# A change to a kernel

A Trainium2 kernel in raw Bass. Each change is traced through the code before it is run; then its result is given, and at the end why.

## The inputs

From the reference program:

~~~python
kernel_name = 'mk_perceiver_d1_seqx_r4_7c4dc3'
~~~

The reference program's inputs, by name, type and shape:

~~~text
x: float32 [1, 128, 256]
ctx_1024: float32 [1, 12544, 256]
L0_xattn_Wq: float32 [256, 256]
L0_xattn_bq: float32 [256]
L0_xattn_Wk: float32 [256, 256]
L0_xattn_bk: float32 [256]
L0_xattn_Wv: float32 [256, 256]
L0_xattn_bv: float32 [256]
L0_attn_w_ln1: float32 [256]
L0_attn_w_ln2: float32 [256]
L0_attn_W_qkvz: float32 [256, 3072]
L0_attn_W_ba: float32 [256, 16]
L0_attn_conv_w: float32 [2048, 4]
L0_attn_dt_bias: float32 [8]
L0_attn_A_log: float32 [8]
L0_attn_gate_norm_w: float32 [128]
L0_attn_W_out: float32 [1024, 256]
L0_attn_W_router: float32 [256, 8]
L0_attn_W_gate_e: float32 [8, 256, 128]
L0_attn_W_up_e: float32 [8, 256, 128]
L0_attn_W_down_e: float32 [8, 128, 256]
L0_ffn_rw1: float32 [256, 1024]
L0_ffn_rb1: float32 [1024]
L0_ffn_rw2: float32 [1024, 8]
L0_ffn_rb2: float32 [8]
L0_ffn_W1: float32 [8, 256, 1024]
L0_ffn_b1: float32 [8, 1024]
L0_ffn_W2: float32 [8, 1024, 256]
L0_ffn_b2: float32 [8, 256]
~~~

## The kernel

This version passes the check below. Parts that the changes do not touch are left out, as marked.

~~~python
from contextlib import ExitStack
import concourse.bass as bass
from concourse import mybir
P = 128
T = 128
D = 256
DC = D // P
S = 12544
GT = 7
NG = S // P // GT
RING = 4
GK = GT * P
HALF = GK // 2
HK, HV = 4, 8
KEY, VAL = HK * P, HV * P
CONV = 2 * KEY + VAL
NCH = CONV // P
E = 8
FF = 1024
FC = FF // P
SLOTS = 4
LEVELS = 7
CHANNELS = (1, 0, 2, 3)
POOL_CHUNKS = 5
BLOCK_LEVEL = 5
V_LEVELS = (4, 5)
LN_EPS, RMS_EPS = 1e-5, 1e-6
NORM = 1.0 / 16.0
# ... lines 29 to 31 left out
ALU = mybir.AluOpType
ACT = mybir.ActivationFunctionType
AX = mybir.AxisListType.X
def columns(sizes):
    at, out = 0, {}
    for name, n in sizes:
        out[name] = (at, at + n)
        at += n
    return out, at
EARLY, EARLY_N = columns([
    ("x", D), ("ident", P), ("w_ln1", DC), ("w_ln2", DC), ("bq", DC), ("bk", DC), ("A_log", HV),
    ("wq", DC * D), ("wkT", DC * D), ("wv", DC * D),
    ("tri", P), ("strict", P), ("m0", P // 2),
    ("masks", 64 * (BLOCK_LEVEL - 1)), ("iota", E), ("ones", 1),
    ("conv_w", 4 * NCH), ("gate_norm", 1),
    ("rb1", FC), ("b1", E * FC), ("dt_bias", HV), ("rb2", E)])
EARLY_CUTS = (0, EARLY["wq"][0], EARLY["wv"][0], EARLY_N)
LATE, LATE_USED = columns([
    ("qkvz", DC * (CONV + VAL)), ("ba", DC * 2 * HV), ("out", HV * D), ("gate", DC * E * P),
    ("up", DC * E * P), ("down", E * D), ("router", DC * E), ("rw1", DC * FF), ("rw2", FC * E)])
EXPERT_N = DC * FF + FC * D
LATE_PARTS = 10
FIRST_PARTS = 5
W_SLOTS = 2
PART_N = -(-LATE_USED // LATE_PARTS)
LATE_N = PART_N * LATE_PARTS
assert NG * GK == S
assert LATE["gate"][0] <= FIRST_PARTS * PART_N
assert RING * DC * GK <= W_SLOTS * EXPERT_N
def perceiver(nc, early, late, experts, ctx, ctx_T, bv, b2, out):
    with ExitStack() as stack:
        def sb(name, cols, dt=F32, rows=P):
            return stack.enter_context(nc.sbuf_tensor(name, [rows, cols], dt))
        def sem(name):
            return stack.enter_context(nc.semaphore(name))
        E_sb = sb("early_sb", EARLY_N)
        W_sb = sb("late_sb", LATE_N + W_SLOTS * EXPERT_N)
        with ExitStack() as overlay:
            w2_hi, h_hi = [overlay.enter_context(nc.sbuf_tensor(name, [P, cols], F32R)) for name, cols in
                           (("w2_hi", 2 * FC * D), ("h_hi", 2 * FF))]
        R1 = sb("ring", RING * GT * D)
        def parts(overlay, name, cols):
            return [overlay.enter_context(nc.sbuf_tensor(f"{name}_{part}", [P, cols], F32R)) for part in ("hi", "lo")]
        with ExitStack() as overlay:
            ctxN = parts(overlay, "ctx", 2 * GT * D)
        late_slots = sb("late_slots", (SLOTS - W_SLOTS) * EXPERT_N)
        with ExitStack() as overlay:
            PT = parts(overlay, "probsT", GK)
        with ExitStack() as overlay:
            w2_lo, h_lo = [overlay.enter_context(nc.sbuf_tensor(name, [P, cols], F32R)) for name, cols in
                           (("w2_lo", 2 * FC * D), ("h_lo", 2 * FF))]
        R2 = sb("work", 8192)
        bv_sb = R2[0:1, 7296:7552]
        sixteenth = R2[0:1, 7552:7552 + P]
        gateT = R2[0:E, 7168:7168 + P]
        b2_sb = sb("b2_sb", D, rows=E)
        psum = stack.enter_context(nc.psum_tensor("psum", [P, 8, 512], F32))
        bank = [psum[:, i, :] for i in range(8)]
        def early_at(name):
            a, b = EARLY[name]
            return E_sb[:, a:b]
        def late_at(name, **kw):
            a, b = LATE[name]
            return W_sb[:, a:b].rearrange("p (c n) -> p c n", **kw)
        x = early_at("x")
        ident = early_at("ident")
        tri = early_at("tri")
        strict = early_at("strict")
        m0 = early_at("m0")
        masks = early_at("masks").rearrange("p (l c) -> p l c", c=64)
# ... lines 102 to 109 left out
        w_gate = late_at("gate", c=DC)
        w_up = late_at("up", c=DC)
        w_down = late_at("down", c=E)
        w_router = late_at("router", c=DC)
        rw1 = late_at("rw1", c=DC)
        rw2 = late_at("rw2", c=FC)
        slots = [W_sb[:, LATE_N + j * EXPERT_N:LATE_N + (j + 1) * EXPERT_N] for j in range(W_SLOTS)]
        slots += [late_slots[:, bass.ts(j, EXPERT_N)] for j in range(SLOTS - W_SLOTS)]
        ring = R1[:, :].rearrange("p (r t d) -> p r t d", r=RING, d=D)
        ringT = W_sb[:, LATE_N:LATE_N + RING * DC * GK].rearrange("p (r c k) -> p r c k", r=RING, c=DC)
        G = R2[:, 4096:4096 + D]
        probs = R2[:, 5888:5888 + GK]
        ctxNv = [part[:, :].rearrange("p (b t d) -> p b t d", b=2, d=D) for part in ctxN]
        probsT = [part[:, :].rearrange("p (t q) -> p t q", q=T) for part in PT]
        AW = R1[:, 0:2048].rearrange("p (h a t) -> p h a t", h=HV, a=2)
        DT = R1[:, 2048:3072].rearrange("p (h t) -> p h t", h=HV)
        gstrict = R1[:, 3072:4096].rearrange("p (h t) -> p h t", h=HV)
        X = R1[:, 4096:5120].rearrange("p (h t) -> p h t", h=HV)
        Y = R1[:, 5120:6144].rearrange("p (h t) -> p h t", h=HV)
# ... lines 129 to 134 left out
        core = R2[:, 7168:8192].rearrange("p (h t) -> p h t", h=HV)
# ... lines 136 to 148 left out
        QT = R2[:, 6784:7040]
        OT = R2[:, 7040:7296]
        scratch = R2[:, 7680:7936]
        hh = sb("hh", D)
        O = sb("O", D)
# ... lines 154 to 164 left out
        def s_(name, a=0, b=None):
            lo, hi = smalls[name]
            return sm[:, lo + a:(hi if b is None else lo + b)]
        names = """early_in tables_in rows_in late_in out_done
            consts_set warm_set eps_set
            late2_in wqk_in dve_chain act_chain pool_chain conv_v steps_zeroed y_free mx_done l_done out_ready y_ident
            ln_var ln_sd ln_xn ln_T ln_xT q_ready q_done g_ready g_done bv_ready
            ctx_hi ctx_lo probsT_hi scores_ready max_ready exp_done alpha_done probs_transposed probsT_lo pv_done acc_done
            o_T o_copied att_ready
            var1_done sd1_done xz_done xz_T xz_copied_dve xz_copied_act x2_copied_act ba_done ba_read u_ready ln1p_done rates_done gs_done
            proj_bank tap0_done conv_done silu_done z_done zs_done
            beta_done sq_done n2_done n2_read kn_in decay_done exp_decay dt_done gram_done aw_done vT_done bv_done
            y_init x_T x_init t_mm t_done ty_mm y_done delta_mm delta_done o_mm osq_done ms_done f_sd f_done core_dve core_act zo_done raw_v core_T coreT_done
            out_mm h_done hsd_done x2_done x2_T x2_copied_dve lg_mm th_in th_done gu_mm gact_done prod_done prod_T prodT_done
# ... lines 179 to 181 left out
        ctx_in = [sem(f"ctx_in{r}") for r in range(RING)]
        ctxT_in = [sem(f"ctxT_in{r}") for r in range(RING)]
        x_done = [sem(f"x_done{r}") for r in range(2)]
        slot_in = [sem(f"slot_in{r}") for r in range(SLOTS)]
        def half(t, c):
            return t[:, c * P:(c + 1) * P]
        def block_pairs(bs):
            return [(slice(r, r + bs), slice(r + bs, r + 2 * bs)) for r in range(0, P, 2 * bs)]
        def slot_full(i, j):
            return i * 16 + 16
        def slot_w2(j):
            return slots[j][:, DC * FF:EXPERT_N].rearrange("p (c n) -> p c n", c=FC)
        block = stack.enter_context(nc.Block())
        @block.sync
        def _(sp):
            def early_part(i, done):
                at = slice(EARLY_CUTS[i], EARLY_CUTS[i + 1])
                sp.dma_start(E_sb[:, at], early[:, at]).then_inc(s[done], 16)
            early_part(0, "early_in")
            early_part(1, "wqk_in")
            sp.dma_start(bv_sb[:, :], bv).then_inc(s["rows_in"], 16)
            sp.dma_start(b2_sb[:, :], b2).then_inc(s["rows_in"], 16)
            ctx_g = ctx.rearrange("(p g t) d -> p g (t d)", p=P, g=NG)
            R1g = R1[:, :].rearrange("p (r n) -> p r n", r=RING)
            def group(g, r):
                sp.dma_start(R1g[:, r, :], ctx_g[:, g, :]).then_inc(ctx_in[r], 16)
            def part(i, done):
                sp.dma_start(W_sb[:, bass.ts(i, PART_N)], late[i, :, :]).then_inc(s[done], 16)
            def group_T(g, r):
                sp.dma_start(ringT[:, r].rearrange("p c k -> p (c k)"), ctx_T[g, :, :]).then_inc(ctxT_in[r], 16)
            def next_T(g, r):
                sp.wait_ge(s["scores_ready"], g + 1)
                group_T(g + RING, r)
            def next_N(g, r):
                sp.wait_ge(s["ctx_lo"], g + 1)
                group(g + RING, r)
            group_T(0, 0)
            group(0, 0)
# ... lines 220 to 224 left out
            for i in range(NG - RING):
                if i + 1 < NG - RING:
                    next_T(i + 1, (i + 1) % RING)
                next_N(i, i % RING)
                if i % 2 == 0:
                    part(i // 2, "late_in")
            for i in range(FIRST_PARTS, LATE_PARTS):
                part(i, "late2_in")
            sp.wait_ge(s["scores_ready"], NG)
            for j in range(SLOTS):
                if j == W_SLOTS:
                    sp.wait_ge(s["pv_done"], NG)
                sp.dma_start(slots[j], experts[j, :, :]).then_inc(slot_in[j], 16)
            for j in range(SLOTS):
                sp.wait_ge(s["y_mm"], j + 3)
                sp.dma_start(slots[j], experts[SLOTS + j, :, :]).then_inc(slot_in[j], 16)
            sp.wait_ge(s["out_ready"], 1)
            sp.dma_start(out, O[:, :]).then_inc(s["out_done"], 16)
            sp.wait_ge(s["out_done"], 16)
        @block.gpsimd
        def _(pool):
# ... lines 246 to 254 left out
            def ctx_lo_parts(g, r):
                pool.wait_ge(s["ctx_hi"], g + 1)
                nc.gpsimd.tensor_tensor(ctxNv[1][:, r % 2], ring[:, r], ctxNv[0][:, r % 2], ALU.subtract).then_inc(s["ctx_lo"], 1)
            with pool.Fori(0, 3) as i:
                for j in range(RING):
                    ctx_lo_parts(i * RING + j, j)
            for g in range(3 * RING, NG):
                ctx_lo_parts(g, g % RING)
            pool.wait_ge(s["pv_done"], NG)
            pool.wait_ge(s["early_in"], 16)
            nc.gpsimd.tensor_copy(Y, ident.rearrange("p (a t) -> p a t", a=1).to_broadcast([P, HV, P])).then_inc(s["y_ident"], 1)
            for i in range(2):
                nc.gpsimd.memset(steps[i], 0.0).then_inc(s["steps_zeroed"], 1)
            pool.wait_ge(s["tables_in"], 16)
            pool.wait_ge(s["rates_done"], 1)
            nc.gpsimd.tensor_tensor(gstrict, strict.rearrange("p (a t) -> p a t", a=1).to_broadcast([P, HV, T]),
                                    s_("g").rearrange("p (h t) -> p h t", t=1).to_broadcast([P, HV, T]), ALU.mult).then_inc(s["gs_done"], 1)
            for b in range(2):
                pool.wait_ge(s["exp_decay"], b + 1)
                d = DT[:, 4 * b:4 * b + 4, :]
                nc.gpsimd.tensor_tensor(d, d, tri.rearrange("p (a t) -> p a t", a=1).to_broadcast([P, 4, T]), ALU.mult).then_inc(s["dt_done"], 1)
            for b in range(2):
                pool.wait_ge(s["raw_v"], b + 1)
                chunks = slice(2 * HK + 4 * b, 2 * HK + 4 * b + 4)
                for d in range(4):
# ... lines 280 to 283 left out
                    if d > 0:
                        nc.gpsimd.tensor_tensor(qkvT[:, chunks, d:T], qkvT[:, chunks, d:T], product, ALU.add)\
                            .then_inc(s["conv_v" if d == 3 else "pool_chain"], 1)
                        pool.wait_ge(s["conv_v"] if d == 3 else s["pool_chain"], b + 1 if d == 3 else 6 * b + 2 * d + 1)
            for lv in range(3, LEVELS):
                pool.wait_ge(s["ty_mm"], 2 * (lv - 2))
                nc.gpsimd.memset(steps[lv % 2], 0.0).then_inc(s["steps_zeroed"], 1)
            with pool.Fori(0, E // SLOTS) as i:
                for j in range(SLOTS):
                    e = i * SLOTS + j
                    pool.wait_ge(s["w2_hi_done"], e + 1)
                    at = slice(0, POOL_CHUNKS)
                    nc.gpsimd.tensor_tensor(w2[1][:, j % 2, at], slot_w2(j)[:, at], w2[0][:, j % 2, at], ALU.subtract).then_inc(s["w2_lo_pool"], 1)
        @block.tensor
        def _(pe):
            def keep_warm(n):
                for _ in range(n):
                    nc.tensor.matmul(bank[7][:, 0:P], warm[:, :], warm[:, :], start=True, stop=True)
            def transposes(pairs, done):
                for o, i in pairs:
                    last = nc.tensor.transpose(o, i, ident)
                last.then_inc(done, 1)
            def wide(o, lhs, rhs, n=DC):
                for c in range(n):
                    last = nc.tensor.matmul(o, lhs(c), rhs(c), start=(c == 0), stop=(c == n - 1))
                return last
# ... lines 310 to 316 left out
            pe.wait_ge(s["consts_set"], 4)
            nc.tensor.matmul(bank[3][:, 0:D], sixteenth[:, :], bv_sb[:, :], start=True, stop=True).then_inc(s["bv_ready"], 1)
            pe.wait_ge(s["ln_xT"], 1)
            for m in range(DC):
                last = wide(half(bank[5], m), lambda c: wq[:, c, m * P:(m + 1) * P], lambda c: half(xT, c))
            last.then_inc(s["q_ready"], 1)
            pe.wait_ge(s["q_done"], 2)
            for m in range(DC):
                wide(half(bank[6], m), lambda c: wkT[:, c, m * P:(m + 1) * P], lambda c: half(QT, c))
            a = EARLY["bk"][0]
            wide(bank[6][:, D:D + 1], lambda c: half(QT, c), lambda c: E_sb[:, a + c:a + c + 1]).then_inc(s["g_ready"], 1)
            def scores(g, r, filled, first=False):
                if not first:
                    pe.wait_ge(s["exp_done"], g - 1)
                pe.wait_ge(ctxT_in[r], filled)
                for hf in range(2):
                    last = wide(bank[2 * (r % 2) + hf][:, 0:HALF], lambda c: G[:, c * P:(c + 1) * P],
                                lambda c: ringT[:, r, c, hf * HALF:(hf + 1) * HALF])
                last.then_inc(s["scores_ready"], 1)
            def probs_transposes(g, first=False):
                pe.wait_ge(s["exp_done"], g + 1)
                if not first:
                    pe.wait_ge(s["probsT_lo"], g * 2)
                for q, tiles in ((0, range(0, 4)), (1, range(4, 7))):
                    transposes([(bank[4 + q][:, (t % 4) * P:(t % 4 + 1) * P], probs[:, t * P:(t + 1) * P]) for t in tiles],
                               s["probs_transposed"])
            def attend(g, r):
                pe.wait_ge(s["acc_done"], g + 1)
                pe.wait_ge(s["ctx_lo"], g + 1)
                terms = [(t, a, b) for tiles in (range(4), range(4, GT)) for a, b in ((0, 0), (1, 0), (0, 1)) for t in tiles]
                for i, (t, a, b) in enumerate(terms):
                    if i == 0:
                        pe.wait_ge(s["probsT_lo"], g * 2 + 1)
                    if i == 4 * 3:
                        pe.wait_ge(s["probsT_lo"], g * 2 + 2)
                    last = nc.tensor.matmul(bank[6 + r % 2][:, 0:D], probsT[a][:, t, :], ctxNv[b][:, r % 2, t, :],
                                            start=(i == 0), stop=(i == len(terms) - 1))
                last.then_inc(s["pv_done"], 1)
            pe.wait_ge(s["g_done"], 3)
            scores(0, 0, 16, first=True)
            scores(1, 1, 16, first=True)
            probs_transposes(0, first=True)
            with pe.Fori(0, 3) as i:
                for j in range(RING):
                    r = (j + 2) % RING
                    scores(i * RING + (j + 2), r, i * 16 + (32 if j >= 2 else 16))
                    attend(i * RING + j, j)
                    probs_transposes(i * RING + (j + 1))
            attend(NG - 2, (NG - 2) % RING)
            probs_transposes(NG - 1)
            attend(NG - 1, (NG - 1) % RING)
            pe.wait_ge(s["tables_in"], 16)
            pe.wait_ge(s["acc_done"], NG + 2)
            transposes([(half(bank[0], c), half(O, c)) for c in range(DC)], s["o_T"])
            pe.wait_ge(s["o_copied"], 1)
            wide(bank[1][:, 0:D], lambda c: half(OT, c), lambda c: wv[:, c, :]).then_inc(s["att_ready"], 1)
            keep_warm(11)
            pe.wait_ge(s["late_in"], 16 * FIRST_PARTS)
            pe.wait_ge(s["xz_done"], 1)
            transposes([(bank[5 + c][:, 0:P], half(xn, c)) for c in range(DC)], s["xz_T"])
            keep_warm(3)
            pe.wait_ge(s["xz_copied_dve"], 1)
            pe.wait_ge(s["xz_copied_act"], 1)
            wide(bank[7][:, 0:2 * HV], lambda c: half(xT, c), lambda c: w_ba[:, c, :]).then_inc(s["ba_done"], 1)
            def project(i):
                for k in range(4):
                    n = 4 * CHANNELS[i] + k
                    last = wide(bank[1 + i][:, k * P:(k + 1) * P], lambda c: w_qkvz[:, c, n * P:(n + 1) * P], lambda c: half(xT, c))
                last.then_inc(s["proj_bank"], 1)
            def project_z(b):
                wide(bank[5 + b][:, :], lambda c: half(xT, c),
                     lambda c: w_qkvz[:, c, CONV + 512 * b:CONV + 512 * (b + 1)]).then_inc(s["z_done"], 1)
            project(0)
            project(1)
# ... lines 391 to 400 left out
            pe.wait_ge(s["sq_done"], 1)
            def lengths(first):
                for c in range(first, first + HK):
                    last = nc.tensor.matmul(bank[0][:, c:c + 1], squares[:, c, :], ones[:, 0:1], start=True, stop=True)
                last.then_inc(s["n2_done"], 1)
            def gram(k, other):
                o = bank[1 + k // 2][:, (k % 2) * 256 + other * P:(k % 2) * 256 + (other + 1) * P]
                return nc.tensor.matmul(o, qkvT[:, HK + k, :], qkvT[:, HK + k if other == 0 else k, :], start=True, stop=True)
# ... lines 409 to 482 left out
            def core_transposes(b):
                pe.wait_ge(s["core_dve"], b + 1)
                pe.wait_ge(s["core_act"], b + 1)
                transposes([(bank[3 + b][:, k * P:(k + 1) * P], core[:, 4 * b + k, :]) for k in range(4)], s["core_T"])
            def project_out(heads):
                pe.wait_ge(s["coreT_done"], heads[0] // 4 + 1)
                for h in heads:
                    last = nc.tensor.matmul(bank[0][:, 0:D], coreT[:, h, :], w_out[:, h, :], start=(h == 0), stop=(h == HV - 1))
                return last
# ... lines 492 to 504 left out
            def gate_up(b, o, w):
                wide(bank[o + b][:, :], lambda c: half(xT, c), lambda c: w[:, c, 512 * b:512 * (b + 1)]).then_inc(s["gu_mm"], 1)
            def products(b):
                pe.wait_ge(s["prod_done"], 4 * b + 4)
                transposes([(bank[3 + b][:, k * P:(k + 1) * P], prod[:, 4 * b + k, :]) for k in range(4)], s["prod_T"])
            def downs(experts):
                pe.wait_ge(s["prodT_done"], experts[0] // 4 + 1)
                for e in experts:
                    last = nc.tensor.matmul(bank[0][:, 0:D], prodT[:, e, :], w_down[:, e, :], start=(e == 0), stop=(e == E - 1))
                return last
# ... lines 515 to 540 left out
            def hidden(i, j):
                w1 = slots[j][:, 0:DC * FF].rearrange("p (c n) -> p c n", c=DC)
                pe.wait_ge(slot_in[j], slot_full(i, j))
                for b in range(2):
                    for k in range(4):
                        n = 4 * b + k
                        last = wide(bank[3 + 2 * (j % 2) + b][:, k * P:(k + 1) * P], lambda c: w1[:, c, n * P:(n + 1) * P], lambda c: half(xT, c))
                    last.then_inc(s["h_mm"], 1)
            def output(i, j):
                e = i * SLOTS + j
                pe.wait_ge(s["y_free"], e + 1)
                pe.wait_ge(s["w2_lo_pool"], e + 1)
                pe.wait_ge(s["w2_lo_dve"], e + 1)
                terms = [(n, a, b) for chunks in (range(4), range(4, FC)) for a, b in ((0, 0), (1, 0), (0, 1)) for n in chunks]
                for t, (n, a, b) in enumerate(terms):
                    if t % 12 == 0:
                        pe.wait_ge(s["h_lo_done"], e * 2 + (t // 12 + 3))
                    last = nc.tensor.matmul(bank[1 + j % 2][:, 0:D], hT[a][:, j % 2, n, :], w2[b][:, j % 2, n, :],
                                            start=(t == 0), stop=(t == len(terms) - 1))
                last.then_inc(s["y_mm"], 1)
# ... lines 561 to 566 left out
            pe.wait_ge(s["gate_done"], 1)
            nc.tensor.transpose(bank[7][0:E, 0:P], s_("gate"), ident).then_inc(s["gate_T"], 1)
            pe.wait_ge(s["gateT_done"], 1)
            nc.tensor.matmul(bank[0][:, 0:D], gateT[:, :], b2_sb[:, :], start=True, stop=True).then_inc(s["b2_mm"], 1)
        @block.scalar
        def _(act):
            chain = [0]
            def link(ins):
                chain[0] += 1
                ins.then_inc(s["act_chain"], 1)
                act.wait_ge(s["act_chain"], chain[0])
# ... lines 578 to 583 left out
            nc.scalar.activation(s_("negA"), early_at("A_log"), ACT.Exp)
            act.wait_ge(s["q_ready"], 1)
            a = EARLY["bq"][0]
            for m in range(DC):
                nc.scalar.activation(QT[:, m * P:(m + 1) * P], bank[5][:, m * P:(m + 1) * P], ACT.Identity,
                                     bias=E_sb[:, a + m:a + m + 1]).then_inc(s["q_done"], 1)
            def exps(g, r, first=False):
                act.wait_ge(s["max_ready"], g + 1)
                if not first:
                    act.wait_ge(s["probs_transposed"], g * 2)
                act.wait_ge(s["acc_done"], g + 1)
                b = r % 2
                nc.scalar.activation(probs[:, :].rearrange("p (z k) -> p z k", z=2), psum[:, 2 * b:2 * b + 2, 0:HALF], ACT.Exp,
                                     bias=s_("nb", b, b + 1), accum_out=s_("rowsum", b, b + 1)).then_inc(s["exp_done"], 1)
                nc.scalar.activation(s_("al", b, b + 1), s_("M", (r + 1) % RING, (r + 1) % RING + 1), ACT.Exp, scale=-1.0,
                                     bias=s_("M", r, r + 1)).then_inc(s["alpha_done"], 1)
            def ctx_hi_parts(g, r, filled, first=False):
                act.wait_ge(ctx_in[r], filled)
                if not first:
                    act.wait_ge(s["pv_done"], g - 1)
                nc.scalar.activation(ctxNv[0][:, r % 2], ring[:, r], ACT.Copy).then_inc(s["ctx_hi"], 1)
            def probs_hi_parts(g, first=False):
                if not first:
                    act.wait_ge(s["pv_done"], g)
                for q, tiles in ((0, 4), (1, 3)):
                    act.wait_ge(s["probs_transposed"], g * 2 + (q + 1))
                    nc.scalar.activation(probsT[0][:, 4 * q:4 * q + tiles, :], bank[4 + q][:, 0:tiles * P].rearrange("p (t q) -> p t q", q=T),
                                         ACT.Copy).then_inc(s["probsT_hi"], 1)
            ctx_hi_parts(0, 0, 16, first=True)
            ctx_hi_parts(1, 1, 16, first=True)
            exps(0, 0, first=True)
            probs_hi_parts(0, first=True)
            with act.Fori(0, 3) as i:
                for j in range(RING):
                    exps(i * RING + (j + 1), (j + 1) % RING)
                    probs_hi_parts(i * RING + (j + 1))
                    ctx_hi_parts(i * RING + (j + 2), (j + 2) % RING, i * 16 + (32 if j >= 2 else 16))
            exps(NG - 1, (NG - 1) % RING)
            probs_hi_parts(NG - 1)
            act.wait_ge(s["o_T"], 1)
            nc.scalar.activation(OT[:, :], bank[0][:, 0:D], ACT.Copy).then_inc(s["o_copied"], 1)
            act.wait_ge(s["var1_done"], 1)
            nc.scalar.activation(s_("sd", 1, 2), s_("mv", 1, 2), ACT.Sqrt, bias=s_("eps", 1, 2), scale=1.0 + RMS_EPS).then_inc(s["sd1_done"], 1)
            nc.scalar.activation(s_("sd", 0, 1), s_("mv", 1, 2), ACT.Sqrt, bias=s_("eps", 0, 1)).then_inc(s["sd1_done"], 1)
            act.wait_ge(s["xz_T"], 1)
            nc.scalar.activation(half(xT, 1), bank[6][:, 0:P], ACT.Copy, scale=s_("w1p", 1, 2)).then_inc(s["xz_copied_act"], 1)
            link(nc.scalar.activation(s_("spare", 1, 2), s_("eps", 3, 4), ACT.Exp))
            act.wait_ge(s["tables_in"], 16)
            act.wait_ge(s["u_ready"], 1)
            link(nc.scalar.activation(s_("au"), s_("u"), ACT.Abs))
            link(nc.scalar.activation(s_("sp"), s_("au"), ACT.Exp, scale=-1.0))
            nc.scalar.activation(s_("au"), s_("sp"), ACT.Ln, bias=s_("eps", 3, 4)).then_inc(s["ln1p_done"], 1)
            for i in range(2):
                act.wait_ge(s["proj_bank"], i + 1)
# ... lines 638 to 645 left out
            for i in range(2):
# ... lines 647 to 651 left out
                if i == 0:
                    nc.scalar.activation(s_("beta"), s_("ba", 0, HV), ACT.Tanh, scale=0.5).then_inc(s["beta_done"], 1)
                act.wait_ge(s["proj_bank"], 3 + i)
                nc.scalar.activation(rawv[:, 4 * i:4 * i + 4, :], bank[3 + i][:, :].rearrange("p (h t) -> p h t", h=4), ACT.Copy).then_inc(s["raw_v"], 1)
            for b in range(2):
                act.wait_ge(s["x_T"], b + 1)
                nc.scalar.activation(X[:, 4 * b:4 * b + 4, :], bank[3 + b][:, :].rearrange("p (h t) -> p h t", h=4), ACT.Copy).then_inc(s["x_init"], 1)
            def silu_v(b):
                act.wait_ge(s["conv_v"], b + 1)
                at = slice(2 * HK + 4 * b, 2 * HK + 4 * b + 4)
                nc.scalar.activation(qkvT[:, at, :], qkvT[:, at, :], ACT.Silu).then_inc(s["silu_done"], 1)
            def copy_x(lv):
                act.wait_ge(s["x_T"], 2 * lv + 1)
                nc.scalar.activation(X[:, 0:4, :], bank[3][:, :].rearrange("p (h t) -> p h t", h=4), ACT.Copy).then_inc(x_done[0], 1)
            silu_v(0)
            for lv in (1, 2, 3):
# ... lines 668 to 730 left out
            with act.Fori(0, E // SLOTS) as i:
                for j in range(SLOTS):
                    e = i * SLOTS + j
                    act.wait_ge(slot_in[j], slot_full(i, j))
                    act.wait_ge(s["y_mm"], e + 1)
                    nc.scalar.activation(w2[0][:, j % 2], slot_w2(j), ACT.Copy).then_inc(s["w2_hi_done"], 1)
                    act.wait_ge(s["h_mm"], e * 2 + 1)
                    act.wait_ge(s["h_lo_done"], e * 2 + 1)
# ... lines 739 to 742 left out
                    act.wait_ge(s["h_act"], e + 1)
                    nc.scalar.activation(hT[0][:, j % 2, 0:4, :], h32[:, 0:4, :], ACT.Copy).then_inc(s["h_hi_done"], 1)
                    act.wait_ge(s["h_dve"], e + 1)
                    nc.scalar.activation(hT[0][:, j % 2, 4:8, :], h32[:, 4:8, :], ACT.Copy).then_inc(s["h_hi_done"], 1)
            act.wait_ge(s["gate_T"], 1)
            nc.scalar.activation(gateT[:, :], bank[7][0:E, 0:P], ACT.Copy).then_inc(s["gateT_done"], 1)
        @block.vector
        def _(dve):
            V = nc.vector
            chain = [0]
            def link(ins):
                chain[0] += 1
                ins.then_inc(s["dve_chain"], 1)
                dve.wait_ge(s["dve_chain"], chain[0])
            def moments(t):
                link(V.bn_stats(s_("stats"), t))
                return V.bn_aggr(s_("mv"), s_("stats"))
            V.memset(s_("marks", 0, 1), 0.0).then_inc(s["y_free"], 2)
            V.memset(s_("marks", 1, 2), 0.0).then_inc(s["y_mm"], 2)
            V.memset(s_("marks", 5, 6), 0.0).then_inc(s["h_lo_done"], 2)
            V.memset(s_("marks", 2, 3), 0.0).then_inc(s["acc_done"], 2)
            dve.wait_ge(s["early_in"], 16)
            moments(x).then_inc(s["ln_var"], 1)
            dve.wait_ge(s["ln_sd"], 1)
            link(V.reciprocal(s_("rs", 0, 1), s_("sd", 0, 1)))
            V.tensor_scalar(xn[:, :], x, s_("mv", 0, 1), s_("rs", 0, 1), ALU.subtract, ALU.mult).then_inc(s["ln_xn"], 1)
            V.tensor_scalar(s_("w1p"), early_at("w_ln1"), 1.0, None, ALU.add).then_inc(s["dve_chain"], 1)
            V.tensor_scalar(s_("w2p"), early_at("w_ln2"), 1.0, None, ALU.add).then_inc(s["dve_chain"], 1)
            chain[0] += 2
            dve.wait_ge(s["ln_T"], 1)
            V.tensor_copy(xT[:, :], bank[4][:, 0:D]).then_inc(s["ln_xT"], 1)
            dve.wait_ge(s["bv_ready"], 1)
            V.tensor_tensor(xb[:, :], bank[3][:, 0:D], x, ALU.add).then_inc(s["g_done"], 1)
            dve.wait_ge(s["g_ready"], 1)
            V.tensor_copy(s_("qb"), bank[6][:, D:D + 1]).then_inc(s["g_done"], 1)
            V.tensor_copy(G, bank[6][:, 0:D]).then_inc(s["g_done"], 1)
            dve.wait_ge(s["g_done"], 3)
            dve.wait_ge(s["consts_set"], 4)
            def maxima(g, r):
                b = r % 2
                dve.wait_ge(s["scores_ready"], g + 1)
                V.tensor_reduce(s_("mx"), psum[:, 2 * b:2 * b + 2, 0:HALF], mybir.AxisListType.XY, ALU.max).then_inc(s["mx_done"], 1)
                dve.wait_ge(s["mx_done"], g * 2 + 1)
                new = s_("M", (r + 1) % RING, (r + 1) % RING + 1)
                V.tensor_scalar(new, s_("mx"), s_("qb"), s_("M", r, r + 1), ALU.add, ALU.max).then_inc(s["mx_done"], 1)
                dve.wait_ge(s["mx_done"], g * 2 + 2)
                V.tensor_scalar(s_("nb", b, b + 1), new, -1.0, s_("qb"), ALU.mult, ALU.add).then_inc(s["max_ready"], 1)
            def accumulate(g, b):
                dve.wait_ge(s["pv_done"], g + 1)
                dve.wait_ge(s["acc_done"], g + 2)
                V.scalar_tensor_tensor(O[:, :], O[:, :], s_("al", b, b + 1), bank[6 + b][:, 0:D], ALU.mult, ALU.add).then_inc(s["acc_done"], 1)
            def sums(g, b, first=False):
                dve.wait_ge(s["exp_done"], g + 1)
                dve.wait_ge(s["alpha_done"], g + 1)
                if not first:
                    dve.wait_ge(s["l_done"], g)
                V.tensor_scalar(s_("l"), s_("l"), s_("al", b, b + 1), s_("rowsum", b, b + 1), ALU.mult, ALU.add).then_inc(s["l_done"], 1)
            def probs_lo_parts(g):
                for q, tiles in ((0, 4), (1, 3)):
                    dve.wait_ge(s["probsT_hi"], g * 2 + (q + 1))
                    V.tensor_tensor(probsT[1][:, 4 * q:4 * q + tiles, :], bank[4 + q][:, 0:tiles * P].rearrange("p (t q) -> p t q", q=T),
                                    probsT[0][:, 4 * q:4 * q + tiles, :], ALU.subtract).then_inc(s["probsT_lo"], 1)
            maxima(0, 0)
            maxima(1, 1)
            sums(0, 0, first=True)
            probs_lo_parts(0)
            with dve.Fori(0, 3) as i:
                for j in range(RING):
                    maxima(i * RING + (j + 2), (j + 2) % RING)
                    sums(i * RING + (j + 1), (j + 1) % 2)
                    accumulate(i * RING + j, j % 2)
                    probs_lo_parts(i * RING + (j + 1))
            g = NG - 1
            accumulate(g - 1, (g - 1) % 2)
            sums(g, g % 2)
            probs_lo_parts(g)
            accumulate(g, g % 2)
            dve.wait_ge(s["l_done"], NG)
            link(V.reciprocal(s_("rl"), s_("l")))
            link(V.tensor_scalar(s_("rl"), s_("rl"), NORM, None, ALU.mult))
            dve.wait_ge(s["att_ready"], 1)
            link(V.scalar_tensor_tensor(x1[:, :], bank[1][:, 0:D], s_("rl"), xb[:, :], ALU.mult, ALU.add))
            moments(x1[:, :]).then_inc(s["var1_done"], 1)
            dve.wait_ge(s["sd1_done"], 1)
            link(V.reciprocal(s_("rs", 1, 2), s_("sd", 1, 2)))
            V.tensor_scalar(xn[:, :], x1[:, :], s_("mv", 0, 1), s_("rs", 1, 2), ALU.subtract, ALU.mult).then_inc(s["xz_done"], 1)
            dve.wait_ge(s["sd1_done"], 2)
            link(V.reciprocal(s_("rs", 0, 1), s_("sd", 0, 1)))
            V.tensor_scalar(h0[:, :], x1[:, :], s_("mv", 0, 1), s_("rs", 0, 1), ALU.subtract, ALU.mult).then_inc(s["h0_done"], 1)
            dve.wait_ge(s["xz_T"], 1)
            V.tensor_scalar(half(xT, 0), bank[5][:, 0:P], s_("w1p", 0, 1), None, ALU.mult).then_inc(s["xz_copied_dve"], 1)
            dve.wait_ge(s["ba_done"], 1)
            V.tensor_copy(s_("ba"), bank[7][:, 0:2 * HV]).then_inc(s["ba_read"], 1)
            dve.wait_ge(s["ba_read"], 1)
            dve.wait_ge(s["tables_in"], 16)
            V.tensor_tensor(s_("u"), s_("ba", HV, 2 * HV), early_at("dt_bias"), ALU.add).then_inc(s["u_ready"], 1)
            dve.wait_ge(s["ln1p_done"], 1)
            link(V.scalar_tensor_tensor(s_("sp"), s_("u"), 0.0, s_("au"), ALU.max, ALU.add))
            V.scalar_tensor_tensor(s_("g"), s_("sp"), -1.0, s_("negA"), ALU.mult, ALU.mult).then_inc(s["rates_done"], 1)
            def taps(i):
                dve.wait_ge(s["tap0_done"], i + 1)
                for d in (1, 2, 3):
                    for k in range(4):
                        n = 4 * CHANNELS[i] + k
                        last = V.scalar_tensor_tensor(qkvT[:, n, d:T], bank[1 + i][:, k * P:(k + 1) * P - d], conv_w[:, n, 3 - d:4 - d],
                                                      qkvT[:, n, d:T], ALU.mult, ALU.add)
                        last.then_inc(s["conv_done" if d == 3 and k == 3 else "dve_chain"], 1)
                    chain[0] += 4 if d < 3 else 3
                    dve.wait_ge(s["dve_chain"], chain[0])
# ... lines 852 to 887 left out
                def first(t, b, z):
                    return t[:, 4 * b:4 * b + 4, :].rearrange("p h (n z w) -> p h n z w", z=2, w=bs)[:, :, :, z, :]
                def four(t):
                    return t.rearrange("p (h n w) -> p h n w", h=4, w=bs)
# ... lines 892 to 946 left out
            def gates(out, half_tanh, tanh_done, scale):
                link(V.max(s_("top"), s_("lg")))
                link(V.max_index(topi[:, :], s_("top"), s_("lg")))
                V.tensor_scalar(s_("dm", 0, 1), s_("top", 0, 1), s_("top", 1, 2), scale, ALU.subtract, ALU.mult).then_inc(s[half_tanh], 1)
                link(V.tensor_copy(s_("idf"), topi[:, :]))
                link(V.tensor_scalar(s_("e1"), early_at("iota"), s_("idf", 0, 1), None, ALU.is_equal))
                link(V.tensor_scalar(s_("e2"), early_at("iota"), s_("idf", 1, 2), None, ALU.is_equal))
                dve.wait_ge(s[tanh_done], 1)
                link(V.tensor_scalar(s_("w", 0, 1), s_("th"), 0.5, 0.5, ALU.mult, ALU.add))
                link(V.tensor_scalar(s_("w", 1, 2), s_("th"), -0.5, 0.5, ALU.mult, ALU.add))
                link(V.tensor_scalar(s_("e1"), s_("e1"), s_("w", 0, 1), None, ALU.mult))
                return V.scalar_tensor_tensor(out, s_("e2"), s_("w", 1, 2), s_("e1"), ALU.mult, ALU.add)
# ... lines 959 to 989 left out
            def add_output(i, j):
                e = i * SLOTS + j
                dve.wait_ge(s["y_mm"], e + 3)
                dve.wait_ge(s["y_free"], e + 2)
                V.scalar_tensor_tensor(O[:, :], bank[1 + j % 2][:, 0:D], sm[:, bass.ds(i * SLOTS + (gcol + j), 1)], O[:, :], ALU.mult, ALU.add)\
                    .then_inc(s["y_free"], 1)
            with dve.Fori(0, E // SLOTS) as i:
                for j in range(SLOTS):
# ... lines 998 to 1007 left out
                    for b in range(2):
                        at = slice(4 * b, 4 * b + 4)
                        dve.wait_ge(s["h_hi_done"], e * 2 + (b + 1))
                        V.tensor_tensor(hT[1][:, j % 2, at, :], h32[:, at, :], hT[0][:, j % 2, at, :], ALU.subtract).then_inc(s["h_lo_done"], 1)
                    if j > 0:
                        add_output(i, j - 1)
# ... lines 1014 to 1017 left out
def _chunks(w):
    k, n = w.shape
    return w.reshape(k // P, P, n).transpose(1, 0, 2).reshape(P, -1)
# ... lines 1021 to 1035 left out
def kernel(**inputs):
# ... lines 1037 to 1041 left out
    def rows(v):
        return np.broadcast_to(v[None, :], (P, v.shape[0]))
    def cols(v):
        return v.reshape(-1, P).T
    e = dict(c)
# ... lines 1047 to 1056 left out
    def by_input(w):
        return w.transpose(1, 0, 2).reshape(w.shape[1], -1)
    w1, w2 = a["L0_ffn_W1"], a["L0_ffn_W2"]
    experts = np.stack([np.concatenate([_chunks(w1[k]), _chunks(w2[k])], axis=1) for k in range(E)])
    late = {
        "qkvz": _chunks(a["L0_attn_W_qkvz"]), "ba": _chunks(a["L0_attn_W_ba"]), "out": _chunks(a["L0_attn_W_out"]),
        "gate": _chunks(by_input(a["L0_attn_W_gate_e"])), "up": _chunks(by_input(a["L0_attn_W_up_e"])),
        "down": a["L0_attn_W_down_e"].transpose(1, 0, 2).reshape(P, -1), "router": _chunks(a["L0_attn_W_router"]),
        "rw1": _chunks(a["L0_ffn_rw1"]), "rw2": _chunks(a["L0_ffn_rw2"]),
    }
    late = np.concatenate([late[name] for name in LATE], axis=1)
    late = np.pad(late, ((0, 0), (0, LATE_N - late.shape[1])))
    late = late.reshape(P, LATE_PARTS, PART_N).transpose(1, 0, 2)
    nc = bacc.Bacc("TRN2", target_bir_lowering=False, num_devices=1)
    ctx = a["ctx_1024"][0]
    ctx_T = ctx.reshape(P, NG, GT, DC, P).transpose(1, 4, 3, 2, 0).reshape(NG, P, DC * GK)
    arrays = {"early": early, "late": late, "experts": experts, "ctx": ctx, "ctx_T": ctx_T,
              "bv": a["L0_xattn_bv"].reshape(1, D), "b2": a["L0_ffn_b2"]}
    arrays = {f"in_{k}": np.ascontiguousarray(v) for k, v in arrays.items()}
    args = [nc.dram_tensor(k, v.shape, mybir.dt.from_np(v.dtype), kind="ExternalInput").ap() for k, v in arrays.items()]
    args.append(nc.dram_tensor("out_0", (1, T, D), F32, kind="ExternalOutput").ap().rearrange("b t d -> (b t) d"))
# ... lines 1078 to 1081 left out
~~~

## The check

Each version is built for the chip and then run in the instruction-level simulator with its race detector on. The run must end, and the outputs must be finite and agree with the reference within bounds. A version can fail by a data race, a semaphore race, a deadlock, NaN or inf, wrong values, a read of memory that it has not written, or a refusal by the build. The simulator fills memory that was never written with NaN and refuses most reads of bytes that still belong to an earlier tile.

## Change 1, to the kernel above

~~~diff
--- before.py
+++ after.py
@@ -47,7 +47,7 @@
     ("rb1", FC), ("b1", E * FC), ("dt_bias", HV), ("rb2", E)])
 EARLY_CUTS = (0, EARLY["wq"][0], EARLY["wv"][0], EARLY_N)
 LATE, LATE_USED = columns([
-    ("qkvz", DC * (CONV + VAL)), ("ba", DC * 2 * HV), ("out", HV * D), ("gate", DC * E * P),
+    ("qkvz", DC * (CONV + VAL)), ("ba", DC * 2 * HV), ("out", HV * D), ("pad", 51), ("gate", DC * E * P),
     ("up", DC * E * P), ("down", E * D), ("router", DC * E), ("rw1", DC * FF), ("rw2", FC * E)])
 EXPERT_N = DC * FF + FC * D
 LATE_PARTS = 10
@@ -56,7 +56,7 @@
 PART_N = -(-LATE_USED // LATE_PARTS)
 LATE_N = PART_N * LATE_PARTS
 assert NG * GK == S
-assert LATE["gate"][0] <= FIRST_PARTS * PART_N
+assert LATE["gate"][0] == FIRST_PARTS * PART_N
 assert RING * DC * GK <= W_SLOTS * EXPERT_N
 def perceiver(nc, early, late, experts, ctx, ctx_T, bv, b2, out):
     with ExitStack() as stack:
@@ -65,18 +65,23 @@
         def sem(name):
             return stack.enter_context(nc.semaphore(name))
         E_sb = sb("early_sb", EARLY_N)
-        W_sb = sb("late_sb", LATE_N + W_SLOTS * EXPERT_N)
+        W_sb = sb("late_sb", FIRST_PARTS * PART_N)
+        def parts(overlay, name, cols):
+            return [overlay.enter_context(nc.sbuf_tensor(f"{name}_{part}", [P, cols], F32R)) for part in ("hi", "lo")]
+        with ExitStack() as overlay:
+            ctxT = parts(overlay, "ctxT", 2 * DC * GK)
+        W2_sb = sb("late2_sb", (LATE_PARTS - FIRST_PARTS) * PART_N)
+        S_sb = sb("slots_sb", W_SLOTS * EXPERT_N)
         with ExitStack() as overlay:
             w2_hi, h_hi = [overlay.enter_context(nc.sbuf_tensor(name, [P, cols], F32R)) for name, cols in
                            (("w2_hi", 2 * FC * D), ("h_hi", 2 * FF))]
         R1 = sb("ring", RING * GT * D)
-        def parts(overlay, name, cols):
-            return [overlay.enter_context(nc.sbuf_tensor(f"{name}_{part}", [P, cols], F32R)) for part in ("hi", "lo")]
         with ExitStack() as overlay:
             ctxN = parts(overlay, "ctx", 2 * GT * D)
         late_slots = sb("late_slots", (SLOTS - W_SLOTS) * EXPERT_N)
         with ExitStack() as overlay:
             PT = parts(overlay, "probsT", GK)
+            G = parts(overlay, "G", D)
         with ExitStack() as overlay:
             w2_lo, h_lo = [overlay.enter_context(nc.sbuf_tensor(name, [P, cols], F32R)) for name, cols in
                            (("w2_lo", 2 * FC * D), ("h_lo", 2 * FF))]
@@ -92,6 +97,8 @@
             return E_sb[:, a:b]
         def late_at(name, **kw):
             a, b = LATE[name]
+            if a >= LATE["gate"][0]:
+                return W2_sb[:, a - FIRST_PARTS * PART_N:b - FIRST_PARTS * PART_N].rearrange("p (c n) -> p c n", **kw)
             return W_sb[:, a:b].rearrange("p (c n) -> p c n", **kw)
         x = early_at("x")
         ident = early_at("ident")
@@ -113,11 +120,11 @@
         w_router = late_at("router", c=DC)
         rw1 = late_at("rw1", c=DC)
         rw2 = late_at("rw2", c=FC)
-        slots = [W_sb[:, LATE_N + j * EXPERT_N:LATE_N + (j + 1) * EXPERT_N] for j in range(W_SLOTS)]
+        slots = [S_sb[:, j * EXPERT_N:(j + 1) * EXPERT_N] for j in range(W_SLOTS)]
         slots += [late_slots[:, bass.ts(j, EXPERT_N)] for j in range(SLOTS - W_SLOTS)]
         ring = R1[:, :].rearrange("p (r t d) -> p r t d", r=RING, d=D)
-        ringT = W_sb[:, LATE_N:LATE_N + RING * DC * GK].rearrange("p (r c k) -> p r c k", r=RING, c=DC)
-        G = R2[:, 4096:4096 + D]
+        ringT = S_sb[:, 0:RING * DC * GK].rearrange("p (r c k) -> p r c k", r=RING, c=DC)
+        ctxTv = [part[:, :].rearrange("p (b c k) -> p b c k", b=2, c=DC) for part in ctxT]
         probs = R2[:, 5888:5888 + GK]
         ctxNv = [part[:, :].rearrange("p (b t d) -> p b t d", b=2, d=D) for part in ctxN]
         probsT = [part[:, :].rearrange("p (t q) -> p t q", q=T) for part in PT]
@@ -169,7 +176,7 @@
             consts_set warm_set eps_set
             late2_in wqk_in dve_chain act_chain pool_chain conv_v steps_zeroed y_free mx_done l_done out_ready y_ident
             ln_var ln_sd ln_xn ln_T ln_xT q_ready q_done g_ready g_done bv_ready
-            ctx_hi ctx_lo probsT_hi scores_ready max_ready exp_done alpha_done probs_transposed probsT_lo pv_done acc_done
+            ctxT_hi ctxT_lo ctx_hi ctx_lo probsT_hi scores_ready max_ready exp_done alpha_done probs_transposed probsT_lo pv_done acc_done
             o_T o_copied att_ready
             var1_done sd1_done xz_done xz_T xz_copied_dve xz_copied_act x2_copied_act ba_done ba_read u_ready ln1p_done rates_done gs_done
             proj_bank tap0_done conv_done silu_done z_done zs_done
@@ -206,11 +213,12 @@
             def group(g, r):
                 sp.dma_start(R1g[:, r, :], ctx_g[:, g, :]).then_inc(ctx_in[r], 16)
             def part(i, done):
-                sp.dma_start(W_sb[:, bass.ts(i, PART_N)], late[i, :, :]).then_inc(s[done], 16)
+                to = W_sb[:, bass.ts(i, PART_N)] if i < FIRST_PARTS else W2_sb[:, bass.ts(i - FIRST_PARTS, PART_N)]
+                sp.dma_start(to, late[i, :, :]).then_inc(s[done], 16)
             def group_T(g, r):
                 sp.dma_start(ringT[:, r].rearrange("p c k -> p (c k)"), ctx_T[g, :, :]).then_inc(ctxT_in[r], 16)
             def next_T(g, r):
-                sp.wait_ge(s["scores_ready"], g + 1)
+                sp.wait_ge(s["ctxT_lo"], g + 1)
                 group_T(g + RING, r)
             def next_N(g, r):
                 sp.wait_ge(s["ctx_lo"], g + 1)
@@ -325,13 +333,15 @@
                 wide(half(bank[6], m), lambda c: wkT[:, c, m * P:(m + 1) * P], lambda c: half(QT, c))
             a = EARLY["bk"][0]
             wide(bank[6][:, D:D + 1], lambda c: half(QT, c), lambda c: E_sb[:, a + c:a + c + 1]).then_inc(s["g_ready"], 1)
-            def scores(g, r, filled, first=False):
+            def scores(g, r, first=False):
                 if not first:
                     pe.wait_ge(s["exp_done"], g - 1)
-                pe.wait_ge(ctxT_in[r], filled)
+                pe.wait_ge(s["ctxT_lo"], g + 1)
+                terms = [(a, b, c) for a, b in ((0, 0), (1, 0), (0, 1)) for c in range(DC)]
                 for hf in range(2):
-                    last = wide(bank[2 * (r % 2) + hf][:, 0:HALF], lambda c: G[:, c * P:(c + 1) * P],
-                                lambda c: ringT[:, r, c, hf * HALF:(hf + 1) * HALF])
+                    for i, (a, b, c) in enumerate(terms):
+                        last = nc.tensor.matmul(bank[2 * (r % 2) + hf][:, 0:HALF], G[a][:, c * P:(c + 1) * P],
+                                                ctxTv[b][:, r % 2, c, hf * HALF:(hf + 1) * HALF], start=(i == 0), stop=(i == len(terms) - 1))
                 last.then_inc(s["scores_ready"], 1)
             def probs_transposes(g, first=False):
                 pe.wait_ge(s["exp_done"], g + 1)
@@ -353,13 +363,13 @@
                                             start=(i == 0), stop=(i == len(terms) - 1))
                 last.then_inc(s["pv_done"], 1)
             pe.wait_ge(s["g_done"], 3)
-            scores(0, 0, 16, first=True)
-            scores(1, 1, 16, first=True)
+            scores(0, 0, first=True)
+            scores(1, 1, first=True)
             probs_transposes(0, first=True)
             with pe.Fori(0, 3) as i:
                 for j in range(RING):
                     r = (j + 2) % RING
-                    scores(i * RING + (j + 2), r, i * 16 + (32 if j >= 2 else 16))
+                    scores(i * RING + (j + 2), r)
                     attend(i * RING + j, j)
                     probs_transposes(i * RING + (j + 1))
             attend(NG - 2, (NG - 2) % RING)
@@ -587,9 +597,10 @@
             for m in range(DC):
                 nc.scalar.activation(QT[:, m * P:(m + 1) * P], bank[5][:, m * P:(m + 1) * P], ACT.Identity,
                                      bias=E_sb[:, a + m:a + m + 1]).then_inc(s["q_done"], 1)
-            def exps(g, r, first=False):
+            def exps(g):
+                r = g % RING
                 act.wait_ge(s["max_ready"], g + 1)
-                if not first:
+                if g > 0:
                     act.wait_ge(s["probs_transposed"], g * 2)
                 act.wait_ge(s["acc_done"], g + 1)
                 b = r % 2
@@ -597,8 +608,9 @@
                                      bias=s_("nb", b, b + 1), accum_out=s_("rowsum", b, b + 1)).then_inc(s["exp_done"], 1)
                 nc.scalar.activation(s_("al", b, b + 1), s_("M", (r + 1) % RING, (r + 1) % RING + 1), ACT.Exp, scale=-1.0,
                                      bias=s_("M", r, r + 1)).then_inc(s["alpha_done"], 1)
-            def ctx_hi_parts(g, r, filled, first=False):
-                act.wait_ge(ctx_in[r], filled)
+            def ctx_hi_parts(g, first=False):
+                r = g % RING
+                act.wait_ge(ctx_in[r], 16 * (g // RING + 1))
                 if not first:
                     act.wait_ge(s["pv_done"], g - 1)
                 nc.scalar.activation(ctxNv[0][:, r % 2], ring[:, r], ACT.Copy).then_inc(s["ctx_hi"], 1)
@@ -609,17 +621,23 @@
                     act.wait_ge(s["probs_transposed"], g * 2 + (q + 1))
                     nc.scalar.activation(probsT[0][:, 4 * q:4 * q + tiles, :], bank[4 + q][:, 0:tiles * P].rearrange("p (t q) -> p t q", q=T),
                                          ACT.Copy).then_inc(s["probsT_hi"], 1)
-            ctx_hi_parts(0, 0, 16, first=True)
-            ctx_hi_parts(1, 1, 16, first=True)
-            exps(0, 0, first=True)
-            probs_hi_parts(0, first=True)
-            with act.Fori(0, 3) as i:
-                for j in range(RING):
-                    exps(i * RING + (j + 1), (j + 1) % RING)
-                    probs_hi_parts(i * RING + (j + 1))
-                    ctx_hi_parts(i * RING + (j + 2), (j + 2) % RING, i * 16 + (32 if j >= 2 else 16))
-            exps(NG - 1, (NG - 1) % RING)
-            probs_hi_parts(NG - 1)
+            def ctxT_hi_parts(g, first=False):
+                r = g % RING
+                act.wait_ge(ctxT_in[r], 16 * (g // RING + 1))
+                if not first:
+                    act.wait_ge(s["scores_ready"], g - 1)
+                nc.scalar.activation(ctxTv[0][:, r % 2], ringT[:, r], ACT.Copy).then_inc(s["ctxT_hi"], 1)
+            ctxT_hi_parts(0, first=True)
+            ctxT_hi_parts(1, first=True)
+            ctx_hi_parts(0, first=True)
+            ctx_hi_parts(1, first=True)
+            for g in range(NG):
+                exps(g)
+                if g + 2 < NG:
+                    ctxT_hi_parts(g + 2)
+                probs_hi_parts(g, first=(g == 0))
+                if 2 <= g + 1 < NG:
+                    ctx_hi_parts(g + 1)
             act.wait_ge(s["o_T"], 1)
             nc.scalar.activation(OT[:, :], bank[0][:, 0:D], ACT.Copy).then_inc(s["o_copied"], 1)
             act.wait_ge(s["var1_done"], 1)
@@ -775,7 +793,8 @@
             V.tensor_tensor(xb[:, :], bank[3][:, 0:D], x, ALU.add).then_inc(s["g_done"], 1)
             dve.wait_ge(s["g_ready"], 1)
             V.tensor_copy(s_("qb"), bank[6][:, D:D + 1]).then_inc(s["g_done"], 1)
-            V.tensor_copy(G, bank[6][:, 0:D]).then_inc(s["g_done"], 1)
+            link(V.tensor_copy(G[0][:, :], bank[6][:, 0:D]))
+            V.tensor_tensor(G[1][:, :], bank[6][:, 0:D], G[0][:, :], ALU.subtract).then_inc(s["g_done"], 1)
             dve.wait_ge(s["g_done"], 3)
             dve.wait_ge(s["consts_set"], 4)
             def maxima(g, r):
@@ -802,21 +821,24 @@
                     dve.wait_ge(s["probsT_hi"], g * 2 + (q + 1))
                     V.tensor_tensor(probsT[1][:, 4 * q:4 * q + tiles, :], bank[4 + q][:, 0:tiles * P].rearrange("p (t q) -> p t q", q=T),
                                     probsT[0][:, 4 * q:4 * q + tiles, :], ALU.subtract).then_inc(s["probsT_lo"], 1)
+            def ctxT_lo_parts(g):
+                r = g % RING
+                dve.wait_ge(s["ctxT_hi"], g + 1)
+                V.tensor_tensor(ctxTv[1][:, r % 2], ringT[:, r], ctxTv[0][:, r % 2], ALU.subtract).then_inc(s["ctxT_lo"], 1)
+            ctxT_lo_parts(0)
+            ctxT_lo_parts(1)
             maxima(0, 0)
             maxima(1, 1)
-            sums(0, 0, first=True)
-            probs_lo_parts(0)
-            with dve.Fori(0, 3) as i:
-                for j in range(RING):
-                    maxima(i * RING + (j + 2), (j + 2) % RING)
-                    sums(i * RING + (j + 1), (j + 1) % 2)
-                    accumulate(i * RING + j, j % 2)
-                    probs_lo_parts(i * RING + (j + 1))
-            g = NG - 1
-            accumulate(g - 1, (g - 1) % 2)
-            sums(g, g % 2)
-            probs_lo_parts(g)
-            accumulate(g, g % 2)
+            for g in range(NG):
+                sums(g, g % 2, first=(g == 0))
+                if g > 0:
+                    accumulate(g - 1, (g - 1) % 2)
+                if g + 2 < NG:
+                    ctxT_lo_parts(g + 2)
+                probs_lo_parts(g)
+                if g + 2 < NG:
+                    maxima(g + 2, (g + 2) % RING)
+            accumulate(NG - 1, (NG - 1) % 2)
             dve.wait_ge(s["l_done"], NG)
             link(V.reciprocal(s_("rl"), s_("l")))
             link(V.tensor_scalar(s_("rl"), s_("rl"), NORM, None, ALU.mult))
@@ -1064,6 +1086,7 @@
         "down": a["L0_attn_W_down_e"].transpose(1, 0, 2).reshape(P, -1), "router": _chunks(a["L0_attn_W_router"]),
         "rw1": _chunks(a["L0_ffn_rw1"]), "rw2": _chunks(a["L0_ffn_rw2"]),
     }
+    late["pad"] = np.zeros((P, LATE["pad"][1] - LATE["pad"][0]), np.float32)
     late = np.concatenate([late[name] for name in LATE], axis=1)
     late = np.pad(late, ((0, 0), (0, LATE_N - late.shape[1])))
     late = late.reshape(P, LATE_PARTS, PART_N).transpose(1, 0, 2)
~~~

### Trace

1. The hunks, in order.
 - `LATE` gains `("pad", 51)` before `gate`; the assert becomes `==`.
 - `W_sb` shrinks to `FIRST_PARTS * PART_N`. New: overlay `ctxT` (hi, lo; F32R, `2 * DC * GK` columns each), `W2_sb`, `S_sb`. `G` becomes an F32R pair beside `PT`.
 - `late_at` sends `gate` and later names to `W2_sb`; `slots` and `ringT` move to `S_sb`; `ctxTv` is added.
 - Semaphores `ctxT_hi` and `ctxT_lo` are added.
 - `part` picks `W_sb` or `W2_sb`; `next_T` waits on `ctxT_lo`.
 - `scores` waits on `ctxT_lo` and runs 6 matmuls per half in banks 0 to 3.
 - ACT: `exps`, `ctx_hi_parts` and the new `ctxT_hi_parts` run in an unrolled loop.
 - DVE: `G` split in two, `ctxT_lo_parts`, unrolled and reordered loop.
 - Host: `late["pad"]` zeros.

2. Layout arithmetic. `qkvz` is 2·(2048+1024) = 6144, `ba` 32, `out` 2048, giving 8224; with the pad, `gate` starts at 8275. The rest is 2048·4 + 16 + 64 = 8272, so `LATE_USED` = 16547, `PART_N` = 1655, and 5·1655 = 8275. The assert holds. The dict is concatenated by `for name in LATE`, so the pad lands in place although it was added last. No tensor straddles `W_sb` and `W2_sb`. `S_sb` has 8192 columns; `ringT` needs 4·2·896 = 7168. The old late area was 16500 columns, the new one 16550: 200 bytes more per partition. The full total cannot be formed, since some allocations are in left-out lines.

3. What shares bytes? `with ExitStack() as overlay: ctxT = parts(overlay, "ctxT", 2 * DC * GK)` closes at once, so its space is released, and `W2_sb` is the next allocation. This is the same idiom by which `w2_hi` lies over `ring`. `ctxT` hi takes columns 0 to 3583 and lo 3584 to 7167 of a region whose next owner is `W2_sb` with 8275 columns. So all of `ctxT` lies under `W2_sb`: parts 5 to 9 of `late` at columns 0, 1655, 3310, 4965 and 6620. Slot 0 of hi is columns 0 to 1791, slot 1 is 1792 to 3583.
 `G` lies after `PT` (1792 columns), at columns 1792 to 2303 of what `R2` later takes. Whether a left-out `R2` view uses those columns during attention is not printed; no guess is made.

4. Is the new scores pipeline ordered? ACT writes hi slot `r % 2` after `act.wait_ge(s["scores_ready"], g - 1)`. For g = 2 that is scores_ready ≥ 1, so `scores(0)` has finished with slot 0; for g = 13 it is ≥ 12, so `scores(11)` is done with slot 1. DVE writes lo after `ctxT_hi >= g + 1`, hence after the same wait. PE reads both after `ctxT_lo >= g + 1`. The DMA into `ringT` slot r waits `ctxT_lo >= g + 1`, and by then both readers of group g have completed. The slots for experts 0 and 1 in `S_sb` wait `scores_ready >= NG`. These accesses are ordered.

5. Can the new queue orders deadlock? Startup: ACT hi(0), hi(1); DVE lo(0), lo(1); PE scores(0), scores(1); DVE maxima(0), maxima(1). ACT exps(0) has `acc_done` at 2, needing 1. It then does hi(2), needing scores_ready 1. DVE sums(0), lo(2), then probs_lo(0) after ACT probs_hi(0), which needs PE's transposes(0), which needs exp_done 1. PE scores(2) needs exp_done 1 and ctxT_lo 3, both available. attend(0) follows with probsT_lo 2.
 Trip g = 1: exps(1) needs probs_transposed 2; DVE sums(1), then accumulate(0) needs pv_done 1 from attend(0); hi(3) needs scores_ready 2; lo(3) follows. ACT probs_hi(1) needs pv_done 1 and transposes(1). PE scores(3) then needs exp_done 2 and ctxT_lo 4. It moves on.
 Last: g = 12 and 13 skip lo and maxima; accumulate(12) runs in trip 13 and accumulate(13) afterwards. `acc_done` ends at 16 = NG + 2, as PE expects. No cycle appears.

6. Small buffers after the reorder. maxima(g+2) rewrites `nb` slot b after sums(g) waited exp_done ≥ g+1. It writes `M` slot (g+3)%4, last read by alpha(g−1), and DVE has waited alpha_done ≥ g+1. exps(g+2) rewrites `al` after acc_done ≥ g+3, that is after accumulate(g). All three close.

7. New operands. `link(V.tensor_copy(G[0][:, :], bank[6][:, 0:D]))` completes before the subtract, which has one PSUM input and one SBUF input, so the limit of one PSUM tensor input per VectorE instruction in the Trainium skill's PSUM page is kept. `g_done` still reaches 3, with the subtract as the last increment. The scores output is 448 fp32 columns, inside one 2 KiB bank, and each group begins with `start=(i == 0)`.

8. When does `W2_sb` first get written? The sync queue, in lines the diff leaves alone, runs
 `for i in range(FIRST_PARTS, LATE_PARTS): part(i, "late2_in")`
 and only afterwards `sp.wait_ge(s["scores_ready"], NG)`. In the old layout these parts went to bytes of their own in `late_sb`, so no wait was needed. Now `to = W2_sb[:, bass.ts(i - FIRST_PARTS, PART_N)]` writes over `ctxT`. Does any earlier wait on the queue cover the last use of `ctxT`?

9. Count those waits. NG = 98 // 7 = 14, so the loop has NG − RING = 10 trips. The last `next_T` is g = 9: `ctxT_lo >= 10`. The last `next_N` is g = 9: `ctx_lo >= 10`. `ctx_lo` 10 needs ctx_hi 10, that is ACT's ctx_hi(9), issued in trip g = 8 after hi(10) and probs_hi(8). So at release, hi(0) to hi(10) precede, but hi(11), hi(12), hi(13) are later ACT instructions, as are DVE's lo(11) to lo(13). The left-out lines 220 to 224 come before the loop and so cannot wait for these without blocking the loop that feeds groups 11 to 13.

10. Follow it. SP releases part 5 (columns 0 to 1654 of `W2_sb`) with no wait on ctxT_hi(12), lo(12) or scores(12). `ctxT_hi_parts(12)` writes hi slot 0, columns 0 to 1791, and PE reads them in `scores(12)`. Nothing makes those wait for `late2_in`, and nothing makes the DMA wait for them. Part 6 meets hi slot 1 for g = 11 and 13, and parts 7 to 9 meet lo. Being late on the sync queue gives no order: the Trainium skill's DMA page states that DMA waits are made by the issuing sequencer before dispatch, and here no such wait exists. Besides the unordered pair, either the last scores are taken from weights or the later `gate` and `up` weights are overwritten by context.

11. Weighing. The ring, slot, PSUM and small-buffer accesses close, and no deadlock was found. The late2 DMAs into bytes of live `ctxT` are unordered against ACT writes, DVE writes and PE reads of groups 11 to 13 on every schedule. Wrong values would be the consequence, but the race detector should meet the unordered accesses first, while the attention loop is still running. The forecast is a failure by a data race in SBUF.

Verdict before the run: it fails with a data race (chance of passing: 4 in 100).

### Result

The version failed with a data race.

~~~text
RaceCondition: Single-core race (core 0)
WRITE(late2_sb) without proper synchronization with prior op READ(ctxT_hi) which is DVE instruction #89, but this WRITE is only synchronized with DVE instructions through #83. The current op is SDMA packets on HWDGE queue of SP (qSPDynamicHW) engines 0,1,2,3,4,5,6,7,8,9,10,11,12,13,14,15 (#38 on engine 0).
Prior Instruction I-2044 : DVE TensorTensor wait:S[ctxT_hi]>=11 out=[dt.float32r@ctxT_lo_set:[[3584, 128], [1, 1792]]] in=[dt.float32@slots_sb_set+3584:[[8192, 128], [1, 1792]], dt.float32r@ctxT_hi_set:[[3584, 128], [1, 1792]]] op=AluOpType.subtract  update:S[ctxT_lo]++1
Current Instruction I-110 :  SP DMACopy out=[dt.float32@late2_sb_set:[[8275, 128], [1, 1655]]] in=[dt.float32@in_late_set+1059200:[[1655, 128], [1, 1655]]] queue=qSPDynamicHW mode=Copy oob_is_err=True cce_op=AluOpType.bypass single_packet=False ant_dge_precooked=True  update:S[late2_in]+=16
~~~

## Trying a fix

Steps 8 to 10 found this. The WRITE, I-110, is part 5: 1059200 = 5·128·1655. The prior I-2044 waits ctxT_hi>=11 and reads slots_sb from 3584 = 2·1792, so it is group 10's `ctxT_lo_parts`, also uncovered by `ctxT_lo >= 10`. The existing `scores_ready >= NG` wait must come first.

~~~diff
--- before.py
+++ after.py
@@ -237,7 +237,7 @@
                 if i % 2 == 0:
                     part(i // 2, "late_in")
+            sp.wait_ge(s["scores_ready"], NG)
             for i in range(FIRST_PARTS, LATE_PARTS):
                 part(i, "late2_in")
-            sp.wait_ge(s["scores_ready"], NG)
             for j in range(SLOTS):
                 if j == W_SLOTS:
~~~

The fourteenth `scores_ready` follows the last PE reads, and `scores(13)` waits `ctxT_lo >= 14`, so every DVE and ACT access to `ctxT` precedes part 5. All loads that feed groups 10 to 13 are issued before the wait, so no cycle should arise, and no count or allocation changes. The remaining risk is the new place of `G`, columns 1792 to 2303 under `R2`, whose users there are not all printed, and the numerical bounds. A pass is likely. Chance of passing: 88 in 100.

The patched version passed the check.

The run confirms that holding parts 5 to 9 until `scores_ready` reaches `NG` lets this version pass; it was not run on a chip. The patch cures the fault: the final scores, and the ACT and DVE work before them, finish before `W2_sb` is written. It gives up the overlap of these loads with the last scores, though they may still run beside the last attends, and it keeps all of change 1. The printed code shows no second place to mend.

## Why change 1 failed

The rule comes from the message and the Trainium skill's DMA page: against another engine's accesses, as here, a DMA is held only by what its issuing sequencer waited for. Before the change no wait was needed here, because parts 5 to 9 went to bytes of `late_sb` that no printed line gives to anything else. On a chip, weights could replace live context operands; not run.

The trace in hindsight. The forecast was right. Steps 8 to 10 decided it: the missing wait, the 10 trips, the overlaid columns.

Step 11 is right in what it names but too narrow: "reads of groups 11 to 13". The hazard begins with group 10 for DVE and PE, since lo(10) and scores(10) are not covered; step 9 listed "lo(11) to lo(13)" as the later DVE work and left lo(10) out. The reported pair is lo(10).

Steps 2 and 3 left the total space and unseen `R2` views open. The patched version passed, which settles both for the simulator. Step 9's use of the left-out lines before the loop was a deduction from its waits.

To carry over. When a buffer is laid over a region that a prefetch DMA fills later, take the waits that come before the DMA on its issuing queue and work out which group they cover for each engine that reads or writes the buffer; here the waits covered DVE and PE through group 9 and ACT through group 10, while groups up to 13 still used the buffer.
